# A change to a kernel

A Trainium2 kernel in raw Bass for eight cores. Each change is traced through the code before it is run; then its result is given, and at the end why.

## The inputs

From the reference program:

~~~python
kernel_name = 'mk_recurrent_d2_jaxref_r8_0ba7a1'
~~~

The reference program's inputs, by name, type and shape, before any split over the cores:

~~~text
L0_attn_x: float32 [4, 256, 512]
L0_attn_wq: float32 [512, 512]
L0_attn_wk: float32 [512, 512]
L0_attn_wv: float32 [512, 512]
L0_attn_wo: float32 [512, 512]
L0_ffn_gate_w: float32 [8, 512]
L0_ffn_gate_b: float32 [8]
L0_ffn_expert_w: float32 [8, 512, 512]
L0_ffn_expert_b: float32 [8, 512]
L1_attn_w_qkv: float32 [768, 512]
L1_attn_b_qkv: float32 [768]
L1_attn_w_dense: float32 [512, 512]
L1_attn_b_dense: float32 [512]
L1_ffn_router_w: float32 [4, 512]
L1_ffn_A: float32 [4, 16, 512]
L1_ffn_B: float32 [4, 512, 16]
~~~

## The kernel

This version passes the check below. Parts that the changes do not touch are left out, as marked.

~~~python
from collections import namedtuple
from contextlib import ExitStack
import numpy as np
import concourse.bass as bass
from concourse import mybir
from concourse.alu_op_type import AluOpType as ALU
F32 = mybir.dt.float32
F16 = mybir.dt.float16
BF16 = mybir.dt.bfloat16
U32 = mybir.dt.uint32
ACT = mybir.ActivationFunctionType
AX = mybir.AxisListType
CORES = 8
BATCH, SEQ, C = 4, 256, 512
P = 128
TILES = SEQ // P
CH = C // P
QT = (TILES, 1)
HEADS, HD = 32, 16
KV_HEADS = 8
GROUP = 4
PAIRS = GROUP // 2
GROUPS = HEADS // GROUP
BLK = 64
MAXROW = 3 * HD
FLAG = MAXROW + 2
BIG = 32768.0
VW = 2 * HD + 1
EXPERTS = 8
RANK, LORA = 16, 4
# ... lines 31 to 33 left out
STEPS = 3 * CH
FIRST = 5
WHOLE = 2
XS, WS = 16.0, 128.0
OUT = 1.0 / (XS * WS)
W_QKV0, W_QKV1 = 1536, 768
LATE = W_QKV0 // 512
UNITS = EXPERTS + 1
ROUTER_AT = EXPERTS
# ... lines 43 to 51 stand in the diff
    ctx = ExitStack()
    with ctx:
        def sb(name, shape, dt=F32):
            return ctx.enter_context(nc.sbuf_tensor(name, shape, dt))
        def ps(name, shape, dt=F32):
            return ctx.enter_context(nc.psum_tensor(name, shape, dt))
        w_all = sb("w_all", [P, EXPERTS, 2, CH, 512], F16)
        w_o0 = sb("w_o0", [P, 2, CH, C], F16)
        w_qkv1 = sb("w_qkv1", [P, 2, CH, W_QKV1], F16)
        w_o1 = sb("w_o1", [P, 2, CH, C], F16)
        w_small = sb("w_small", [P, 2, CH, W_SMALL], F16)
        w_b = sb("w_b", [P, 2, 512], F16)
        bias = sb("bias", [P, 2, 512], F16)
        slots = sb("slots", [P, SLOTS, SLOT])
        const = sb("const", [P, W_CONST])
# ... lines 67 to 73 stand in the diff
        upper = sb("upper", [P, P], F16)
        mask_qk = sb("mask_qk", [P, P], BF16)
        mask_kq = sb("mask_kq", [P, P], BF16)
        minus_half = sb("minus_half", [P, TILES])
        x0 = sb("x0", [P, TILES, C])
        xn = sb("xn", [P, TILES, C])
        ffn = sb("ffn", [P, TILES, C])
        th = xn
        result = ffn[:, 0, :]
        stats = sb("stats", [P, TILES, 6])
        mv = sb("mv", [P, TILES, 2])
        var_eps = sb("var_eps", [P, TILES])
        rstd = sb("rstd", [P, TILES])
        xT = sb("xT", [P, 2, CH, SEQ], F16)
        xT_at = nc.sbuf_base - 2 * CH * SEQ * 2
        xs = [[nc.alloc_sbuf_tensor_at(f"xs{i}{c}", [P, SEQ], F16, offset=xT_at + 2 * SEQ * (CH * i + c)) for c in range(CH)] for i in range(2)]
        x_nat = ffn[:].rearrange("p t n -> p (t n)").bitcast(F16).rearrange("p (i t n) -> p i t n", i=2, t=TILES)
        aT = [sb(f"aT{l}", [P, 2, CH, P * QT[l]], F16) for l in range(2)]
        qs = [sb(f"qs{l}", [P, QT[l], HEADS, BLK], F16) for l in range(2)]
        ks0, ks1 = sb("ks0", [P, TILES, HEADS, BLK], F16), sb("ks1", [P, TILES, KV_HEADS, 2, BLK], F16)
        ks = [ks0[:], ks1[:].rearrange("p t h r k -> p t (h r) k")]
        y_split = ks0[:].rearrange("p t h k -> p (t h k)")[:, 0:2 * TILES * C].rearrange("p (i t n) -> p i t n", i=2, t=TILES)
        vs = [sb("vs0", [P, TILES, HEADS, VW], F16), sb("vs1", [P, TILES, KV_HEADS, VW], F16)]
# ... lines 97 to 101 left out
        p32 = sb("p32", [P, 4 * 512])
        rot, cosx = p32, p32[:, W_QKV1:2 * W_QKV1]
        p_his = sb("p_his", [P, 2, 3 * 512], F16)
        p_hi = [p_his[:, i, :] for i in range(2)]
        x32T = p_his[:].rearrange("p i n -> p (i n)").bitcast(F32)[:, 0:CH * SEQ].rearrange("p (c n) -> p c n", c=CH)
        p_lo = sb("p_lo", [P, 3 * 512], F16)
# ... lines 108 to 110 left out
        recip = sb("recip", [P, TILES, GROUP])
# ... lines 112 to 116 left out
        chosen = sb("chosen", [P, TILES, EXPERTS], F16)
# ... lines 118 to 132 left out
        mid = sb("mid", [P, LORA * RANK])
# ... lines 134 to 139 left out
        psO = ps("psO", [P, 512])
        tT = psT[:, :].bitcast(F16)
        o_ps = psO[:, 0:TILES * GROUP * (HD + 1)].rearrange("p (t h v) -> p t h v", t=TILES, h=GROUP)
        both = """x_in xn bn mv var rstd xt_ps xt_hi xt_lo proj small rope v_hi v_lo qk_hi qk_again qk_lo cleared logits top top_at top_f
# ... lines 144 to 153 stand in the diff
        def block_of(e):
            return (e + LATE) % EXPERTS
        def weight(name, dst, src, at, width):
            step = SLOT // width
# ... lines 158 to 163 left out
        for part in range(3):
# ... lines 165 to 168 left out
        for e in range(EXPERTS):
            weight(f"exp{e}", w_all[:, block_of(e)], a["w_exp"][e], 0, 512)
        weight("o0", w_o0, a["w_o0"], 0, C)
        weight("kv1", w_qkv1, a["w_kv1"], 512, 256)
        weight("q1", w_qkv1, a["w_q1"], 0, 512)
# ... lines 174 to 182 stand in the diff
            return dst, slot[:, 0:dst.shape[2]]
# ... lines 184 to 190 stand in the diff
            def until(self, up_to):
                lo, self.count = self.count, max(self.count, up_to)
                return range(lo, self.count)
        def heads(x, lo, hi):
            return x[:, lo:hi].rearrange("p (h d) -> p h d", d=HD)
        def stacks(l, t, part):
            if part == 1:
                return ks0[:, t] if l == 0 else ks1[:, t]
            return qs[0][:, t] if l == 0 else qs[1][:, 0, part // 2 * HEADS // 2:(part // 2 + 1) * HEADS // 2]
        def stacked(l, part, lo, hi):
            src = heads(rot, lo, hi)
            return src.unsqueeze(2).broadcast_to([P, KV_HEADS, 2, HD]) if l == 1 and part == 1 else src
# ... lines 203 to 205 left out
        def number0(t, part):
            return TILES * part + t
        def done(l, t):
            return t + 1 if l == 0 else TILES - t
        def maxima_before(n):
# ... lines 211 to 256 stand in the diff
        K_AT = PAIRS * SEQ
        def turned_queries(l):
            w = P * QT[l]
# ... lines 260 to 262 left out
        def queries(x, pair):
            return qT[x.group % 2][:, pair, :] if x.layer == 0 else qT1[:, x.group, pair, :]
        def keys(x, pair):
# ... lines 266 to 292 left out
        def chunked(x):
            return x is not None and x.group % 2 == 1
        @block.sync
# ... lines 296 to 314 stand in the diff
            pool.affine_select(out=mask_qk[:], in_=mask_qk[:], compare_op=ALU.is_ge, fill=NEG, base=0,
                               pattern=[[-1, P]], channel_multiplier=1).then_inc(s["masks"], 1)
            pool.affine_select(out=mask_kq[:], in_=mask_kq[:], compare_op=ALU.is_ge, fill=NEG, base=0,
                               pattern=[[1, P]], channel_multiplier=-1).then_inc(s["masks"], 1)
# ... lines 319 to 326 left out
            def clear_keys():
                pool.wait_ge(s["expert"], UNITS)
                pool.memset(w_all[:, LATE].rearrange("p a c n -> p (a c n)").bitcast(F32), 0.0).then_inc(s["off_diag"], 1)
            clear(0)
            pool.iota(iota, [[int(XS), SEQ]], base=0, channel_multiplier=0, allow_small_or_imprecise_dtypes=True)
            pool.memset(upper[:], XS).then_inc(s["upper"], 1)
# ... lines 333 to 345 stand in the diff
                        m = number0(t, part)
                        lo, hi = 512 * m, 512 * (m + 1)
                    else:
                        m, lo, hi = PROJ1[t, part]
                    pool.wait_ge(s[f"qk_hi{l}"], m + 1)
                    dst, src, low = stacks(l, t, part), stacked(l, part, lo, hi), (2 if part == 1 else 1) * HD
                    pool.tensor_tensor(dst[..., low:low + HD], src, dst[..., 0:HD], ALU.subtract).then_inc(s[f"qk_lo{l}"], 1)
            def low_parts(x):
                w = low_share(x)
# ... lines 355 to 360 stand in the diff
                pool.wait_ge(s["gather"], 2)
                pool.memset(ffn[:], 0.0).then_inc(s["ffn_in"], 1)
                for x in these:
                    low_parts(x)
                clear_keys()
            def run1(these):
# ... lines 367 to 381 stand in the diff
                    act.activation(dst[:, 0], src, ACT.Copy, scale=WS).then_inc(s["w_hi"], 1)
            def job(bank, kind, *at):
                ps = bank_of[bank]
                half = ps.bitcast(F16)
                if kind in ("weights", "high"):
                    split(*at)
                elif kind == "turn":
                    l, t = at
                    act.wait_ge(s[f"xt_ps{l}"], done(l, t))
# ... lines 391 to 395 left out
                elif kind == "proj":
# ... lines 397 to 408 left out
                    elif part == 1:
                        act.wait_ge(s["proj1"], PROJ1[t, part][0] + 1)
                        act.activation(vs[1][:, t, :, 0:HD], heads(ps, 128, 256), ACT.Copy, scale=OUT).then_inc(s["v_hi1"], 1)
                elif kind == "stack":
                    l, t, part = at
                    if l == 0:
                        m = number0(t, part)
                        lo, hi = 512 * m, 512 * (m + 1)
                    else:
                        m, lo, hi = PROJ1[t, part]
# ... lines 419 to 429 stand in the diff
                        last = act.activation(xs[0][c][:], psBW[:, c // 2, SEQ * (c % 2):SEQ * (c % 2 + 1)], ACT.Copy)
                    last.then_inc(s["xs_hi"], 1)
                elif kind == "chosen":
                    act.wait_ge(s["chosen_T"], 1)
                    act.activation(permT[:], half[:, 0:TILES * SEQ].rearrange("p (t n) -> p t n", t=TILES), ACT.Copy, scale=XS * WS).then_inc(s["permT"], 1)
                    act.activation(chosenT[:], half[0:EXPERTS, TILES * SEQ:(TILES + 1) * SEQ], ACT.Copy, scale=XS).then_inc(s["chosenT"], 1)
                elif kind == "split_y":
                    t, = at
                    act.wait_ge(s["mixed"], UNITS - 1 + t)
                    act.activation(y_split[:, 0, t, :], ffn[:, t, :], ACT.Copy, scale=OUT).then_inc(s["y_hi"], 1)
# ... lines 440 to 461 left out
            def turned(x):
                act.wait_ge(s["t1"], x.n + 1)
                act.activation(qT[x.group % 2][:], turned_queries(x.layer), ACT.Copy)
                if x.n > 1:
                    act.wait_ge(s["st"], x.n - 1)
                dst, src = kT[x.group % 2], tT[:, K_AT:K_AT + PAIRS * SEQ].rearrange("p (j n) -> p j n", j=PAIRS)
                act.activation(dst[BLK:P, :, 1, :], src[BLK:P], ACT.Copy).then_inc(s["q_t"], 1)
# ... lines 469 to 471 left out
            def softmax(x, part):
                n, w = x.n, score_banks(x.layer)
                scale = HD ** -0.5 if x.layer == 0 else 1.0 / HD
                src = scores_place(x).rearrange("p a n -> p (a n)")
                if part == 0:
                    act.wait_ge(s["st"], n + 1)
                    if n > 1:
                        act.wait_ge(s["pv"], last_in_high_place(x))
                    act.activation(high_place(x), src, ACT.Exp, scale=scale).then_inc(s["p_hi"], 1)
                else:
                    if n:
                        act.wait_ge(s["p_lo"], last_in_place(x))
                    if last_in_place(x) > SHARED[0]:
                        act.wait_ge(s["p_lo_rest"], sum(m < last_in_place(x) for m in SHARED))
                    act.activation(exact_place(x), src, ACT.Exp, scale=scale).then_inc(s["p32"], 1)
            def chunk_hi(x):
                l, c = x.layer, x.group // 2
# ... lines 489 to 501 stand in the diff
                    if k + 2 < GROUPS:
                        turned(these[k + 2])
                    if k > 2 and k % 2 == 1:
# ... lines 505 to 516 stand in the diff
                for k in range(GROUPS + 1):
                    if k:
# ... lines 519 to 525 left out
                    for x in beside1.get(k, []) if k else []:
                        job(*x)
# ... lines 528 to 534 stand in the diff
                dve.wait_ge(s["const"], 16)
                dve.wait_ge(s[name], value)
            so_far = Pieces()
            def split(up_to):
                for i in so_far.until(up_to):
                    dst, src = piece(i)
                    dve.wait_ge(s["w_hi"], halves(i + 1))
                    dve.scalar_tensor_tensor(out=dst[:, 1], in0=src, scalar=WS, in1=dst[:, 0],
                                             op0=ALU.mult, op1=ALU.subtract).then_inc(s["w_lo"], 1)
# ... lines 544 to 551 left out
            def norm_x(l, t):
                dve.wait_ge(s[f"rstd{l}"], done(l, t))
                dve.tensor_scalar(xn[:, t, :], x0[:, t, :], mv[:, t, 0:1], rstd[:, t:t + 1],
                                  ALU.subtract, ALU.mult).then_inc(s[f"xn{l}"], 1)
# ... lines 556 to 610 left out
            def gates():
# ... lines 612 to 619 left out
                dve.tensor_scalar(r_gate[:], r_exp[:], r_rec[:, 0:1], LORA_SCALE * OUT * XS,
                                  ALU.mult, ALU.mult).then_inc(s["r_gate"], 1)
                dve.wait_ge(s["r_gate"], 1)
                dve.wait_ge(s["mid_raw"], 1)
                each = mid[:].rearrange("p (e r) -> p e r", e=LORA)
                dve.tensor_tensor(each, each, r_gate[:].unsqueeze(2).broadcast_to([P, LORA, RANK]), ALU.mult).then_inc(s["mid"], 1)
                dve.wait_ge(s["mid"], 1)
                dve.tensor_copy(mid16[:, 0, :], mid[:]).then_inc(s["mid_hi"], 1)
# ... lines 628 to 633 stand in the diff
                    dve.memset(ks[l][:, 1, :, FLAG], 0.0)
                    if l == 0:
                        dve.memset(qs[l][:, 0, :, FLAG], 0.0)
                    last_ = dve.memset(qs[l][:, QT[l] - 1, :, FLAG], BIG)
                last_.then_inc(s["flags"], 1)
            def job(bank, kind, *at):
# ... lines 640 to 647 stand in the diff
                    t, = at
                    norm_var(1, t, t + 1, done(1, t))
                elif kind == "norm1":
                    norm_x(1, *at)
                elif kind == "turn":
                    l, t = at
                    tok = slice(t * P, (t + 1) * P)
                    dve.wait_ge(s[f"xt_hi{l}"], done(l, t))
                    dve.scalar_tensor_tensor(out=xT[:, 1, :, tok], in0=ps.rearrange("p (c n) -> p c n", c=CH), scalar=XS,
                                             in1=xT[:, 0, :, tok], op0=ALU.mult, op1=ALU.subtract).then_inc(s[f"xt_lo{l}"], 1)
# ... lines 658 to 665 left out
                elif kind == "gather" and at[0] == 1:
                    dve.wait_ge(s["gather"], 2)
# ... lines 668 to 672 left out
                elif kind == "choose":
                    (choose, route)[at[0]]()
                elif kind == "split_y":
                    t, = at
# ... lines 677 to 682 stand in the diff
                    l, t, part = at
                    if l == 0 and part < 2:
                        m = number0(t, part)
                        dst = rot[:, 512 * m:512 * (m + 1)]
                        dve.wait_ge(s["rot"], number0(t, part) + 1)
                        dve.scalar_tensor_tensor(out=dst, in0=ps, scalar=rope0[:, t, 0:1], in1=dst,
                                                 op0=ALU.mult, op1=ALU.add).then_inc(s["rope0"], 1)
                    if l == 1:
                        n_h, half = KV_HEADS if part == 1 else HEADS // 2, HD // 2
                        w = HD * n_h
                        m, at_lo, at_hi = PROJ1[t, part]
                        dst = heads(rot, at_lo, at_hi)
# ... lines 695 to 697 left out
                        for lo in (0, half):
                            hi = half - lo
                            last_ = dve.tensor_tensor(dst[:, :, lo:lo + half], heads(ps, 0, w)[:, :, hi:hi + half],
# ... lines 701 to 739 left out
                    dve.tensor_tensor(x0[:, t, :], x0[:, t, :], ffn[:, t, :], ALU.add).then_inc(s["resid"], 1)
# ... lines 741 to 769 left out
                dve.tensor_copy(dst[0:BLK, :, 0, :], src[0:BLK]).then_inc(s["k_t"], 1)
# ... lines 771 to 780 left out
                    dve.tensor_reduce(out, src, AX.X, ALU.max, negate=True).then_inc(s["s_max"], 1)
            def outputs(x):
# ... lines 783 to 792 left out
                dst = attn[l][:, :, at:at + GROUP * HD].rearrange("p t (h d) -> p t h d", d=HD)
                dve.tensor_tensor(dst, o_ps[:, 0:w, :, 0:HD], recip[:, 0:w].unsqueeze(3).broadcast_to([P, w, GROUP, HD]),
                                  ALU.mult).then_inc(s[f"attn{l}"], 1)
            def low_rest(x):
                lo, hi = low_share(x), 512 * score_banks(x.layer)
                dve.wait_ge(s["p32"], x.n + 1)
                dve.wait_ge(s["pv"], last_low(x))
                dve.tensor_tensor(low_place(x)[:, lo:hi], exact_place(x)[:, lo:hi], high_place(x)[:, lo:hi],
                                  ALU.subtract).then_inc(s["p_lo_rest"], 1)
            def chunk_lo(x):
                l, c = x.layer, x.group // 2
                dve.wait_ge(s[f"at_hi{l}"], c + 1)
                dve.scalar_tensor_tensor(out=aT[l][:, 1, c, :], in0=turned_chunk(l), scalar=XS, in1=aT[l][:, 0, c, :],
                                         op0=ALU.mult, op1=ALU.subtract).then_inc(s[f"at_lo{l}"], 1)
            loaded = []
# ... lines 808 to 818 stand in the diff
                loaded.append(dve.value_load(first[0:1, 0:1], min_val=1, max_val=EXPERTS))
                for k in range(GROUPS):
# ... lines 821 to 829 left out
                    split(split_by[2 * k + 2])
                    job(0, "expert", k)
                    if k:
# ... lines 833 to 843 stand in the diff
                    if k + 1 < GROUPS:
                        maxima(these[k + 1])
# ... lines 846 to 852 left out
                    if k < GROUPS:
                        for x in beside1.get(k, []):
                            job(*x)
                outputs(these[GROUPS - 1])
# ... lines 857 to 884 stand in the diff
                at = slice(t * P, (t + 1) * P)
                steps = [(c, i, j) for c in range(CH) for i, j in ((0, 0), (0, 1), (1, 0))]
                for c, i, j in steps[slice(*part)]:
                    last_ = pe.matmul(out, lhs[:, i, c, at], w[:, j, c, lo:lo + out.shape[1]], start=start and (c, i, j) == steps[0],
                                      stop=(c, i, j) == steps[-1])
                return last_
            def whole_product(out, t):
                pe.wait_ge(s["x_32"], t + 1)
                at = slice(t * P, (t + 1) * P)
                for c in range(CH):
                    if c % 2 == 0:
                        pe.wait_ge(*staged(c // 2))
                    last_ = pe.matmul(out, x32T[:, c, at], piece(c // 2)[1][:, c % 2, :], start=c == 0, stop=c == CH - 1)
                return last_
            def unit_product(out, u):
# ... lines 900 to 902 left out
                for c, i, j in steps:
                    last_ = pe.matmul(out, xs[i][c][:, at], w[:, j, c, :], start=(c, i, j) == steps[0], stop=(c, i, j) == steps[-1])
# ... lines 905 to 916 left out
            def turn_qk(x):
                g, n = x.group, x.n
                if g == 0:
                    pe.wait_ge(s["qk_lo0"], 2 * TILES)
                    pe.wait_ge(s["qk_again0"], 2 * TILES)
                    pe.wait_ge(s["cleared0"], 1)
                    pe.wait_ge(s["flags"], 1)
                if n > 1:
                    pe.wait_ge(s["qm_t"], n - 1)
                turn_q(x)
                for t in range(TILES):
                    for j in range(PAIRS):
                        at, h = K_AT + j * SEQ + t * P, GROUP * g + 2 * j
                        last = pe.transpose(tT[:, at:at + P], ks0[:, t, h:h + 2, :].rearrange("p h k -> p (h k)"), ident16[:])
                last.then_inc(s["t1"], 1)
# ... lines 932 to 1054 left out
            def job(bank, kind, *at, lo=0, hi=STEPS):
# ... lines 1056 to 1066 left out
                if kind == "turn":
                    l, t = at
                    pe.wait_ge(s[f"xn{l}"], done(l, t))
                    for c in range(CH):
                        last_ = pe.transpose(ps[:, c * P:(c + 1) * P], xn[:, t, c * P:(c + 1) * P], ident32)
                    last_.then_inc(s[f"xt_ps{l}"], 1)
                elif kind == "small":
                    l, = at
                    pe.wait_ge(s["w_lo"], halves(until["small"]))
                    pe.wait_ge(s[f"xt_lo{l}"], TILES)
                    for i in range(QT[l]):
                        width = EXPERTS if l == 0 else W_SMALL - ROUTER_AT
                        last_ = product(ps[:, width * i:width * (i + 1)], xT, i + TILES - QT[l], w_small, (0, ROUTER_AT)[l])
                    last_.then_inc(s[f"small{l}"], 1)
                elif kind == "proj":
# ... lines 1082 to 1089 stand in the diff
                            last_.then_inc(s["v_ps"] if part == 2 else s["proj0"], 1)
                    else:
                        w, row, b_at, w_at = (256, B_KV, 0, 512) if part == 1 else (256, B_Q, 128 * part, 128 * part)
                        pe.wait_ge(s["w_lo"], halves(until["kv1" if part == 1 else "q1"]))
                        pe.wait_ge(s["xt_lo1"], done(1, t))
                        add_row(ps[:, 0:w], row, b_at)
                        product(ps[:, 0:w], xT, t, w_qkv1, w_at, start=False).then_inc(s["proj1"], 1)
                elif kind == "ranks":
                    pe.wait_ge(s["chosen"], 1)
# ... lines 1099 to 1106 left out
                    for k in range(TILES):
                        last_ = pe.matmul(ps[:, EXPERTS * TILES:EXPERTS * (TILES + 1)], ones[:], below[:, k, :], start=k == 0, stop=k == TILES - 1)
# ... lines 1109 to 1165 left out
                elif kind == "queries":
# ... lines 1167 to 1170 left out
                    for j in range(HEADS // 4):
                        h = HEADS // 2 * hf + 2 * j
                        last_ = pe.transpose(half[:, j * P:(j + 1) * P], qs[1][:, 0, h:h + 2, :].rearrange("p h k -> p (h k)"), ident16[:])
                    last_.then_inc(s["queries1"], 1)
                elif kind == "keys":
# ... lines 1176 to 1178 left out
                    for h in range(KV_HEADS // 2):
                        for t in range(TILES):
                            last_ = pe.transpose(half[:, h * SEQ + t * P:h * SEQ + (t + 1) * P],
                                                 ks1[:, t, KV_HEADS // 2 * hf + h].rearrange("p r k -> p (r k)"), ident16[:])
                    last_.then_inc(s["keys1"], 1)
                elif kind == "mid":
                    pe.wait_ge(s["mid_lo"], 1)
                    pe.wait_ge(s["p32"], TILES * GROUPS - 1)
                    pe.transpose(half[:, 0:P], mid16[:].rearrange("p a n -> p (a n)"), ident16[:]).then_inc(s["mid_ps"], 1)
                elif kind == "delta":
                    pe.wait_ge(s["w_lo"], halves(N))
                    pe.wait_ge(s["s_max"], maxima_before(TILES * GROUPS))
                    pe.wait_ge(s["midT"], 1)
                    for j in range(2):
                        last_ = pe.matmul(ps, midT[0:(P, P // 2)[j], :], w_b[0:(P, P // 2)[j], j, :], start=j == 0, stop=j == 1)
                    last_.then_inc(s["delta"], 1)
                elif kind == "out1":
                    pe.wait_ge(s["at_lo1"], hi // 3)
                    last_ = product(ps, aT[1], 0, w_o1, 0, start=False, part=(lo, hi))
                    if hi == STEPS:
# ... lines 1199 to 1212 stand in the diff
                    if k + 1 < GROUPS:
                        pe.wait_ge(s["k_t"], k + 2)
                    turn_q(these[k]).then_inc(s["t2"], 1)
                    if k + 1 < GROUPS:
                        scores(these[k + 1], 0, 2)
                    if k + 2 < GROUPS:
                        turn_qk(these[k + 2])
                    if k > 2 and k % 2 == 1:
                        turn_chunk(these[k - 2])
# ... lines 1222 to 1227 stand in the diff
                job(7, "expert", EXPERTS)
                values(these[GROUPS - 1])
                job(out0_bank(1), "out0", 1)
                turn_chunk(these[GROUPS - 1])
                job(y_bank(1), "y", 1)
            def run1(these):
                pe.wait_ge(s["at_lo0"], CH)
# ... lines 1235 to 1259 left out
                mid, delta = beside1[GROUPS]
# ... lines 1261 to 1267 left out
            def out1_bias(bank, _):
                pe.wait_ge(s["s_max"], maxima_before(TILES * GROUPS))
# ... lines 1270 to 1276 stand in the diff
    v = {k: np.asarray(w) for k, w in inputs.items()}
    rows = np.arange(W_QKV1).reshape(KV_HEADS, GROUP + 2, HD)
    order = np.concatenate([rows[:, :GROUP].ravel(), rows[:, GROUP].ravel(), rows[:, GROUP + 1].ravel()])
# ... lines 1280 to 1289 left out
    w_qkv1 = v["L1_attn_w_qkv"][order]
# ... lines 1291 to 1304 left out
    for core in range(CORES):
        b, half = divmod(core, TILES)
        tokens = np.arange(SEQ).reshape(TILES, P)[[1 - half, half]]
        t = tokens.astype(np.float32)[:, :, None]
        freq = (t * inv).astype(np.float32)
        tables = [np.concatenate([np.cos(t) * OUT, -np.sin(t) * OUT, np.sin(t) * OUT], axis=2),
# ... lines 1311 to 1317 stand in the diff
    nc = _bacc.Bacc("TRN2", target_bir_lowering=False, num_devices=1)
    aps = {name[3:]: nc.dram_tensor(name, x.shape, mybir.dt.from_np(x.dtype), kind="ExternalInput").ap() for name, x in in_maps[0].items()}
    aps["out"] = nc.dram_tensor("out", (P, C), F32, kind="ExternalOutput").ap()
# ... lines 1321 to 1323 left out
~~~

## The check

Each version is built for the chip and then run in the instruction-level simulator with its race detector on. The run must end, and the outputs must be finite and agree with the reference within bounds. A version can fail by a data race, a semaphore race, a deadlock, NaN or inf, wrong values, a read of memory that it has not written, or a refusal by the build. The simulator fills memory that was never written with NaN and refuses most reads of bytes that still belong to an earlier tile.

## Change 1, to the kernel above

~~~diff
--- before.py
+++ after.py
@@ -43,9 +43,9 @@
 A_AT = EXPERTS + LORA
 W_SMALL = A_AT + LORA * RANK
 SLOTS = 6
+EXTRA = 5
 SLOT = 1024
-ROPE0, COS1, SIN1, IOTA, SHUT, GATE_B, IDENT = 0, 6, 38, 70, 78, 79, 87
-W_CONST = IDENT + P
+ROPE0, COS1, SIN1, IOTA, SHUT, GATE_B, W_CONST = 0, 6, 38, 70, 78, 79, 87
 B_EXP, B_O, B_Q, B_KV = 0, 32, 64, 96
 Turn = namedtuple("Turn", "layer group n")
 def build(nc, a):
@@ -67,7 +67,8 @@
         rope0 = const[:, ROPE0:COS1].rearrange("p (t n) -> p t n", t=TILES)
         cos1 = const[:, COS1:SIN1].rearrange("p (t n) -> p t n", t=TILES)
         sin1 = const[:, SIN1:IOTA].rearrange("p (t n) -> p t n", t=TILES)
-        iota8, shut, gate_bias, ident32 = const[:, IOTA:SHUT], const[:, SHUT:GATE_B], const[:, GATE_B:IDENT], const[:, IDENT:W_CONST]
+        iota8, shut, gate_bias = const[:, IOTA:SHUT], const[:, SHUT:GATE_B], const[:, GATE_B:W_CONST]
+        ident32 = sb("ident32", [P, P])[:]
         ident16 = sb("ident16", [P, P], F16)
         identb = sb("identb", [P, P], BF16)
         ones = sb("ones", [P, P], F16)
@@ -144,10 +145,10 @@
             attn at_ps at_hi at_lo out th gated weighed"""
         one = """const x_32 x_out w_hi w_lo ones made masks rot cosx swap flags
             mid_raw chosen chosen_T chosenT permT ranks place slot_of early first perm upper nat_hi nat_lo gather xs_hi xs_lo sel twice apart mine ffn_in expert mixed y_hi y_lo y_ps resid
-            t1 q_t k_t s_ps s_max t2 qm_t st p32 p_hi p_lo p_lo_rest pv recip
+            t1 q_t k_t s_ps s_max t2 qm_t st p32 p_hi p_lo p_lo_rest pv recip ident
             r_bias r_exp r_first r_sel r_eg r_sum r_rec r_gate mid mid_hi mid_lo mid_ps midT delta v_ps final
             queries1 keys1 q_in k_in off_diag"""
-        names = one.split() + [n + l for n in both.split() for l in "01"] + [f"staged{i}" for i in range(SLOTS)]
+        names = one.split() + [n + l for n in both.split() for l in "01"] + [f"staged{i}" for i in range(SLOTS + EXTRA)]
         s = {n: ctx.enter_context(nc.semaphore("s_" + n)) for n in names}
         block = ctx.enter_context(nc.Block())
         pieces, until = [], {}
@@ -174,9 +175,19 @@
         weight("o1", w_o1, a["w_o1"], 0, C)
         small_weight("b", w_b[:], a["w_b"])
         N = len(pieces)
+        late = [w_o0[:].rearrange("p a c n -> p (a c n)").bitcast(F32), w_qkv1[:].rearrange("p a c n -> p (a c n)").bitcast(F32)]
+        def slot_no(i):
+            return i if i < SLOTS + EXTRA else (i - SLOTS - EXTRA) % SLOTS
+        def piece_ahead(i):
+            return i - SLOTS - EXTRA if i < 2 * SLOTS + EXTRA else i - SLOTS
+        def slot_at(n):
+            if n < SLOTS:
+                return slots[:, n, :]
+            half, n = (late[0], n - SLOTS) if n < SLOTS + 2 else (late[1], n - SLOTS - 2)
+            return half[:, SLOT * n:SLOT * (n + 1)]
         def piece(i):
             dst, src = pieces[i]
-            slot = slots[:, i % SLOTS, :]
+            slot = slot_at(slot_no(i))
             if len(dst.shape) == 4:
                 c, w = dst.shape[2:]
                 return dst, slot[:, 0:c * w].rearrange("p (c w) -> p c w", c=c)
@@ -184,7 +195,8 @@
         def halves(n):
             return n - WHOLE
         def staged(i):
-            return s[f"staged{i % SLOTS}"], 16 * (i // SLOTS + 1)
+            again = 0 if i < SLOTS + EXTRA else (i - SLOTS - EXTRA) // SLOTS + 1
+            return s[f"staged{slot_no(i)}"], 16 * (again + 1)
         split_by = [until["exp0"] + k for k in range(2 * GROUPS + 2)]
         class Pieces:
             count = WHOLE
@@ -211,46 +223,42 @@
             return 3 * min(n, GROUPS) + 2 * max(n - GROUPS, 0)
         def score_banks(l):
             return 3 if l == 0 else 2
-        W = [("weights", i) for i in range(N + 1)]
-        start = [("norm0", 0), ("norm0", 1), ("turn", 0, 0), ("turn", 0, 1), ("keep_warm", 3), ("flags",), ("natural",), W[4], ("proj", 0, 0, 0), W[5], ("proj", 0, 1, 0),
-                 ("stack", 0, 0, 0), W[6], ("small", 0), ("choose", 0), ("stack", 0, 1, 0), W[7], ("proj", 0, 0, 1), ("ranks",), W[8], ("proj", 0, 1, 1),
-                 ("stack", 0, 0, 1), W[9], ("proj", 0, 0, 2), ("stack", 0, 1, 1), ("proj", 0, 1, 2)]
-        lead = [("sel",), ("gather", 0), ("gather", 1)]
-        between = [("out0_rest", 1), ("gate", 1), ("out0", 0), ("y", 0), ("out0_rest", 0), ("weigh", 1), ("resid", 1), ("var", 1), ("gate", 0), ("weigh", 0), ("norm1", 1), ("resid", 0), ("var", 0),
-                   ("turn", 1, 1), ("keep_warm", 6), ("norm1", 0), ("high", until["o1"]), W[until["o1"] - 1], ("proj", 1, 1, 0), ("turn", 1, 0), ("stack", 1, 1, 0), ("proj", 1, 1, 1), ("high", N),
-                   ("proj", 1, 0, 1), ("stack", 1, 1, 1), ("stack", 1, 0, 1), ("queries", 0),
-                   ("proj", 1, 1, 2), ("keys", 0), ("small", 1), ("stack", 1, 1, 2), ("choose", 1)]
-        beside1 = {0: [(6, "keys", 1), (0, "queries", 1)], GROUPS - 2: [(0, "gates"), (0, "weights", until["o1"])], GROUPS - 1: [(0, "weights", N)], GROUPS: [(3, "mid"), (1, "delta")]}
+        start_pe = [("turn", 0, 0), ("turn", 0, 1), ("keep_warm", 2), ("proj", 0, 0, 0), ("proj", 0, 1, 0), ("small", 0), ("proj", 0, 0, 1), ("ranks",), ("proj", 0, 1, 1),
+                    ("proj", 0, 0, 2)]
+        start_act = [("turn", 0, 0), ("turn", 0, 1), ("weights", 4), ("proj", 0, 0, 0), ("weights", 5), ("proj", 0, 1, 0), ("weights", 7), ("proj", 0, 0, 1),
+                     ("stack", 0, 0, 0), ("stack", 0, 1, 0), ("proj", 0, 1, 1), ("stack", 0, 0, 1), ("stack", 0, 1, 1), ("proj", 0, 0, 2), ("weights", 8)]
+        start_dve = [("turn", 0, 0), ("flags",), ("turn", 0, 1), ("natural",), ("weights", 4), ("proj", 0, 0, 0), ("weights", 5), ("proj", 0, 1, 0), ("small", 0), ("choose", 0),
+                     ("weights", 7), ("proj", 0, 0, 1), ("ranks",), ("again", 0, 0), ("again", 1, 0), ("proj", 0, 1, 1), ("again", 0, 1), ("again", 1, 1), ("proj", 0, 0, 2), ("weights", 8)]
+        start_pool = [("natural",), ("stack", 0, 0, 0), ("stack", 0, 1, 0), ("stack", 0, 0, 1), ("stack", 0, 1, 1)]
+        between_pe = [("out0_rest", 1), ("y", 0), ("out0", 0), ("out0_rest", 0), ("turn", 1, 1), ("keep_warm", 4), ("proj", 1, 1, 0), ("turn", 1, 0), ("proj", 1, 1, 1),
+                      ("proj", 1, 0, 1), ("queries", 0), ("proj", 1, 1, 2), ("keys", 0), ("small", 1)]
+        between_act = [("gate", 1), ("gate", 0), ("turn", 1, 1), ("high", until["o1"] - 1), ("turn", 1, 0), ("stack", 1, 1, 0), ("proj", 1, 1, 1), ("proj", 1, 0, 1),
+                       ("stack", 1, 1, 1), ("stack", 1, 0, 1), ("queries", 0), ("proj", 1, 1, 2), ("keys", 0), ("stack", 1, 1, 2), ("high", N)]
+        between_dve = [("gate", 1), ("weigh", 1), ("resid", 1), ("var", 1), ("norm1", 1), ("gate", 0), ("weigh", 0), ("turn", 1, 1), ("resid", 0), ("var", 0), ("norm1", 0),
+                       ("proj", 1, 1, 0), ("turn", 1, 0), ("proj", 1, 1, 1), ("proj", 1, 0, 1), ("proj", 1, 1, 2), ("keys", 0), ("small", 1)]
+        between_pool = [("var", 1), ("var", 0), ("stack", 1, 1, 0), ("stack", 1, 1, 1), ("stack", 1, 0, 1), ("stack", 1, 1, 2)]
+        beside1 = {0: [(6, "keys", 1), (0, "queries", 1)], 2: [(0, "choose", 1)], GROUPS - 2: [(0, "gates"), (0, "weights", until["o1"])], GROUPS - 1: [(0, "weights", N)],
+                   GROUPS: [(3, "mid"), (1, "delta")]}
         end = [(2, "out1"), (2, "add")]
         bank_of = [psW, psS[:, 0, :], psS[:, 1, :], psB[:, 0, :], psB[:, 1, :], psB[:, 2, :], psO[:], psT[:]]
-        OFF_PE = ("high", "norm0", "flags", "natural", "norm1", "weigh", "var", "gate", "gates", "add", "weights", "stack", "resid", "choose", "split_y")
+        OFF_PE = ("gates", "add", "weights", "choose", "split_y")
         def on_pe(x):
             return x[0] not in OFF_PE
         def out0_bank(t):
             return (2, 1)[t]
         def y_bank(t):
             return (4, 3)[t]
-        def banked(jobs, order):
-            out, i = [], 0
-            for x in jobs:
-                if x[0] in ("out0", "out0_rest"):
-                    out.append((out0_bank(x[1]), *x))
-                    continue
-                if x[0] in ("y", "gate"):
-                    out.append((y_bank(x[1]), *x))
-                    continue
-                if x[0] == "gather":
-                    out.append(((3, 5)[x[1]], *x))
-                    continue
-                out.append((order[i % len(order)], *x))
-                i += on_pe(x)
-            return out
-        def program(job, run0, run1):
-            for x in banked(start, (0, 1, 6, 2, 4, 3, 5, 1, 6, 0, 2)):
-                job(*x)
+        START_BANK = {("turn", 0, 0): 0, ("turn", 0, 1): 1, ("proj", 0, 0, 0): 2, ("proj", 0, 1, 0): 4, ("small", 0): 3, ("proj", 0, 0, 1): 5, ("proj", 0, 1, 1): 6,
+                      ("ranks",): 2, ("proj", 0, 0, 2): 1, ("keep_warm", 2): 6}
+        BETWEEN_BANK = {("turn", 1, 1): 5, ("keep_warm", 4): 0, ("proj", 1, 1, 0): 6, ("turn", 1, 0): 0, ("proj", 1, 1, 1): 1, ("proj", 1, 0, 1): 2, ("queries", 0): 5,
+                        ("proj", 1, 1, 2): 6, ("keys", 0): 0, ("small", 1): 5, ("out0", 0): 2, ("out0", 1): 1, ("out0_rest", 0): 2, ("out0_rest", 1): 1,
+                        ("y", 0): 4, ("y", 1): 3, ("gate", 0): 4, ("gate", 1): 3}
+        def program(job, start, run0, between, run1):
+            for x in start:
+                job(START_BANK.get(x, 0), *x)
             run0(turns(0))
-            for x in banked(between, (5, 0, 6, 0, 1, 2, 5, 6, 0, 5)):
-                job(*x)
+            for x in between:
+                job(BETWEEN_BANK.get(x, 0), *x)
             run1(turns(1))
             for x in end:
                 job(*x)
@@ -296,19 +304,28 @@
         def _(sp):
             for t in range(TILES):
                 sp.dma_start(x0[:, t, :], a["x"][:, t, :]).then_inc(s[f"x_in{t}"], 16)
-            sp.dma_start(const[:], a["const"]).then_inc(s["const"], 16)
             for i in range(N):
-                if SLOTS <= i < SLOTS + WHOLE:
-                    sp.wait_ge(s["proj0"], TILES)
-                elif i >= SLOTS:
-                    sp.wait_ge(s["w_lo"], halves(i - SLOTS + 1))
+                if i == WHOLE:
+                    sp.dma_start(const[:], a["const"]).then_inc(s["const"], 16)
+                if i >= SLOTS + EXTRA:
+                    if piece_ahead(i) < WHOLE:
+                        sp.wait_ge(s["proj0"], TILES)
+                    else:
+                        sp.wait_ge(s["w_lo"], halves(piece_ahead(i) + 1))
                 sp.dma_start(piece(i)[1], pieces[i][1]).then_inc(staged(i)[0], 16)
             sp.wait_ge(s["final"], 1)
             sp.dma_start(a["out"], result).then_inc(s["x_out"], 16)
             sp.wait_ge(s["x_out"], 16)
         @block.gpsimd
         def _(pool):
+            pool.memset(ident32, 1.0).then_inc(s["ident"], 1)
             pool.memset(minus_half[:], -0.5).then_inc(s["masks"], 1)
+            pool.wait_ge(s["ident"], 1)
+            pool.affine_select(out=ident32, in_=ident32, compare_op=ALU.is_ge, fill=0.0, base=0,
+                               pattern=[[-1, P]], channel_multiplier=1).then_inc(s["ident"], 1)
+            pool.wait_ge(s["ident"], 2)
+            pool.affine_select(out=ident32, in_=ident32, compare_op=ALU.is_ge, fill=0.0, base=0,
+                               pattern=[[1, P]], channel_multiplier=-1).then_inc(s["ident"], 1)
             pool.memset(mask_qk[:], 0.0).then_inc(s["masks"], 1)
             pool.memset(mask_kq[:], 0.0).then_inc(s["masks"], 1)
             pool.wait_ge(s["masks"], 3)
@@ -333,13 +350,15 @@
             pool.wait_ge(s["upper"], 1)
             pool.affine_select(out=upper[:], in_=upper[:], compare_op=ALU.is_gt, fill=0.0, base=0,
                                pattern=[[1, P]], channel_multiplier=-1).then_inc(s["upper"], 1)
-            def rms(l, lo, hi, count):
-                pool.wait_ge(s[f"var{l}"], count)
-                pool.tensor_tensor(rstd[:, lo:hi], var_eps[:, lo:hi], minus_half[:, lo:hi], ALU.pow).then_inc(s[f"rstd{l}"], 1)
+            def rms(l, t):
+                pool.wait_ge(s[f"var{l}"], done(l, t))
+                pool.tensor_tensor(rstd[:, t:t + 1], var_eps[:, t:t + 1], minus_half[:, t:t + 1], ALU.pow).then_inc(s[f"rstd{l}"], 1)
             def job(_, kind, *at):
                 if kind == "var":
-                    t, = at
-                    rms(1, t, t + 1, done(1, t))
+                    rms(1, *at)
+                elif kind == "natural":
+                    pool.wait_ge(s["xn0"], TILES)
+                    pool.tensor_scalar(x_nat[:, 0], xn[:], XS, None, ALU.mult).then_inc(s["nat_hi"], 1)
                 elif kind == "stack":
                     l, t, part = at
                     if l == 0:
@@ -355,6 +374,8 @@
                 pool.wait_ge(s["p32"], x.n + 1)
                 if last_low(x):
                     pool.wait_ge(s["pv"], last_low(x))
+                else:
+                    pool.wait_ge(s["chosen_T"], 1)
                 pool.tensor_tensor(low_place(x)[:, 0:w], exact_place(x)[:, 0:w], high_place(x)[:, 0:w],
                                    ALU.subtract).then_inc(s["p_lo"], 1)
             def run0(these):
@@ -367,15 +388,17 @@
                 for x in these:
                     low_parts(x)
             for t in range(TILES):
-                rms(0, t, t + 1, t + 1)
+                rms(0, t)
             clear(1)
-            program(job, run0, run1)
+            program(job, start_pool, run0, between_pool, run1)
         @block.scalar
         def _(act):
             so_far = Pieces()
             def split(up_to):
                 for i in so_far.until(up_to):
                     act.wait_ge(*staged(i))
+                    if i == until[f"exp{EXPERTS - 1}"]:
+                        act.wait_ge(s["w_lo"], halves(SLOTS + EXTRA))
                     if i == until[f"exp{EXPERTS - LATE - 1}"]:
                         act.wait_ge(s["v_ps"], TILES)
                     dst, src = piece(i)
@@ -419,11 +442,9 @@
                     dst = stacks(l, t, part)
                     act.wait_ge(s[f"rope{l}"], m + 1)
                     act.activation(dst[..., 0:HD], stacked(l, part, lo, hi), ACT.Copy).then_inc(s[f"qk_hi{l}"], 1)
-                    j = 1 if part == 1 else 2
-                    act.activation(dst[..., j * HD:(j + 1) * HD], stacked(l, part, lo, hi), ACT.Copy).then_inc(s[f"qk_again{l}"], 1)
-                elif kind == "natural":
-                    act.wait_ge(s["xn0"], TILES)
-                    act.activation(x_nat[:, 0], xn[:], ACT.Copy, scale=XS).then_inc(s["nat_hi"], 1)
+                    if l == 1:
+                        j = 1 if part == 1 else 2
+                        act.activation(dst[..., j * HD:(j + 1) * HD], stacked(l, part, lo, hi), ACT.Copy).then_inc(s["qk_again1"], 1)
                 elif kind == "gather" and at[0] == 0:
                     act.wait_ge(s["gather"], 1)
                     for c in range(CH):
@@ -489,13 +510,12 @@
                 act.wait_ge(s[f"at_ps{l}"], c + 1)
                 act.activation(aT[l][:, 0, c, :], turned_chunk(l), ACT.Copy, scale=XS).then_inc(s[f"at_hi{l}"], 1)
             def run0(these):
+                job(3, "gather", 0)
                 turned(these[0])
-                for x in banked(lead, (2,)):
-                    job(*x)
+                split(split_by[0] - 1)
+                turned(these[1])
+                job(6, "proj", 0, 1, 2)
                 split(split_by[0])
-                turned(these[1])
-                job(6, "chosen")
-                split(split_by[1])
                 for k in range(GROUPS):
                     with_maxima(these[k])
                     split(split_by[2 * k + 2])
@@ -505,12 +525,13 @@
                         chunk_hi(these[k - 2])
                     softmax(these[k], 0)
                     softmax(these[k], 1)
+                    if k == 0:
+                        job(6, "chosen")
                     split(split_by[2 * k + 3])
                 job(0, "split_y", 0)
-                split(until["kv1"])
+                split(until["q1"])
                 job(0, "split_y", 1)
                 chunk_hi(these[GROUPS - 1])
-                split(until["q1"])
             def run1(these):
                 for x in beside1[0]:
                     job(*x)
@@ -528,7 +549,7 @@
                 chunk_hi(these[GROUPS - 1])
             act.wait_ge(s["masks"], 1)
             act.activation(r_bias[:], minus_half[:, 0:1], ACT.Exp)
-            program(job, run0, run1)
+            program(job, start_act, run0, between_act, run1)
         @block.vector
         def _(dve):
             def wait_alone(name, value):
@@ -628,6 +649,7 @@
                 dve.wait_ge(s["mid_hi"], 1)
                 dve.tensor_tensor(mid16[:, 1, :], mid[:], mid16[:, 0, :], ALU.subtract).then_inc(s["mid_lo"], 1)
             def flags():
+                dve.wait_ge(s["const"], 16)
                 for l in range(2):
                     n_k = (HEADS, 2 * KV_HEADS)[l]
                     dve.tensor_copy(ks[l][:, 0, :, FLAG], shut.broadcast_to([P, n_k]))
@@ -640,8 +662,6 @@
                 ps = bank_of[bank]
                 if kind == "weights":
                     split(*at)
-                elif kind == "norm0":
-                    norm_x(0, *at)
                 elif kind == "flags":
                     flags()
                 elif kind == "var":
@@ -677,6 +697,12 @@
                     dve.wait_ge(s["y_hi"], t + 1)
                     dve.scalar_tensor_tensor(out=y_split[:, 1, t, :], in0=ffn[:, t, :], scalar=OUT, in1=y_split[:, 0, t, :],
                                              op0=ALU.mult, op1=ALU.subtract).then_inc(s["y_lo"], 1)
+                elif kind == "again":
+                    t, part = at
+                    m = number0(t, part)
+                    dst, j = stacks(0, t, part), 1 if part == 1 else 2
+                    dve.wait_ge(s["qk_hi0"], m + 1)
+                    dve.tensor_copy(dst[..., j * HD:(j + 1) * HD], dst[..., 0:HD]).then_inc(s["qk_again0"], 1)
                 elif kind == "gates":
                     gates()
                 elif kind == "proj":
@@ -808,11 +834,12 @@
             def in_second(u):
                 return (EXPERTS - loaded[0] + u) & EXPERTS
             def run0(these):
+                job(2, "sel")
+                job(5, "gather", 1)
                 k_turned(these[0])
-                for x in banked(lead, (2,)):
-                    job(*x)
                 maxima(these[0], 0, 2)
                 k_turned(these[1])
+                job(6, "proj", 0, 1, 2)
                 maxima(these[0], 2, 3)
                 split(split_by[0])
                 dve.wait_ge(s["first"], 1)
@@ -833,11 +860,12 @@
                         outputs(these[k - 1])
                 low_rest(these[GROUPS - 1])
                 job(0, "split_y", 0)
+                split(until["q1"] - 1)
                 job(7, "expert", EXPERTS)
                 job(0, "split_y", 1)
                 outputs(these[GROUPS - 1])
+                split(until["q1"])
                 chunk_lo(these[GROUPS - 1])
-                split(until["q1"] - 1)
             def run1(these):
                 maxima(these[0])
                 for k in range(GROUPS + 1):
@@ -857,28 +885,29 @@
                 for x in beside1[GROUPS]:
                     job(*x)
                 chunk_lo(these[GROUPS - 1])
+            dve.memset(ones[:], XS).then_inc(s["ones"], 1)
             for i in range(2):
                 dve.memset(kT[i][BLK:P, :, 0, :], 0.0)
                 dve.memset(kT[i][0:BLK, :, 1, :], 0.0)
             for l in range(2):
                 dve.memset(vs[l][:, :, :, HD:HD + 1], 1.0)
             dve.memset(logits[1][:, :, LORA:8], NEG)
-            dve.memset(ones[:], XS).then_inc(s["ones"], 1)
+            dve.wait_ge(s["ident"], 3)
+            dve.tensor_copy(ident16[:], ident32)
+            dve.tensor_copy(identb[:], ident32).then_inc(s["made"], 1)
             for t in range(TILES):
                 dve.wait_ge(s[f"x_in{t}"], 16)
                 norm_stats(0, t)
                 norm_var(0, t, t + 1, t + 1)
-            dve.wait_ge(s["const"], 16)
-            dve.tensor_copy(ident16[:], ident32)
-            dve.tensor_copy(identb[:], ident32).then_inc(s["made"], 1)
-            program(job, run0, run1)
+                norm_x(0, t)
+            program(job, start_dve, run0, between_dve, run1)
         @block.tensor
         def _(pe):
             def keep_warm(out, n):
                 for _ in range(n):
                     pe.matmul(out, ones[:], ones[:].unsqueeze(1).broadcast_to([P, GROUP, P]), start=True, stop=True)
             pe.wait_ge(s["ones"], 1)
-            keep_warm(psO[:], 12)
+            keep_warm(psO[:], 10)
             pe.wait_ge(s["made"], 1)
             pe.wait_ge(s["masks"], 5)
             def product(out, lhs, t, w, lo, start=True, part=(0, STEPS)):
@@ -1082,8 +1111,12 @@
                     l, t, part = at
                     if l == 0:
                         if part:
-                            pe.wait_ge(s["w_lo"], halves(until[f"qkv0_{part}"]))
-                            last_ = product(ps, xT, t, w_all[:, part], 0, part=(lo, hi))
+                            for at_lo, at_hi, late_ in ((0, STEPS // 2, 1), (STEPS // 2, STEPS, 0)):
+                                if lo <= at_lo and at_hi <= hi:
+                                    pe.wait_ge(s["w_lo"], halves(until[f"qkv0_{part}"] - late_))
+                                    if part == 1:
+                                        pe.wait_ge(s["xt_lo0"], t + 1)
+                                    last_ = product(ps, xT, t, w_all[:, part], 0, part=(at_lo, at_hi))
                         else:
                             last_ = whole_product(ps, t)
                         if hi == STEPS:
@@ -1199,14 +1232,16 @@
                         last_.then_inc(s["out1"], 1)
             loaded = []
             def run0(these):
-                turn_qk(these[0])
-                for x in banked(lead, (2,)):
-                    job(*x)
+                job(2, "sel")
+                job(3, "gather", 0)
+                job(5, "gather", 1)
                 pe.wait_ge(s["first"], 1)
                 loaded.append(pe.value_load(first[0:1, 0:1], min_val=1, max_val=EXPERTS))
+                turn_qk(these[0])
+                job(6, "proj", 0, 1, 2, hi=STEPS // 2)
                 scores(these[0], 0, 2)
                 turn_qk(these[1])
-                job(6, "chosen")
+                job(6, "proj", 0, 1, 2, lo=STEPS // 2)
                 scores(these[0], 2, 3)
                 for k in range(GROUPS):
                     pe.wait_ge(s["s_max"], maxima_before(k + 1))
@@ -1222,6 +1257,8 @@
                     scores_t(these[k])
                     if k + 1 < GROUPS:
                         scores(these[k + 1], 2, 3)
+                    if k == 0:
+                        job(6, "chosen")
                     job(0, "expert", k)
                     if k:
                         values(these[k - 1])
@@ -1270,7 +1307,7 @@
                 add_row(bank_of[bank], B_O)
             def job_or_rest(bank, kind, *at):
                 job(bank, kind, *at, lo=STEPS - 3 if kind == "out1" else 0)
-            program(job_or_rest, run0, run1)
+            program(job_or_rest, start_pe, run0, between_pe, run1)
 def kernel(**inputs):
     import concourse.bacc as _bacc
     from concourse.bass_utils import run_bass_kernel_spmd as _run
@@ -1311,7 +1348,7 @@
                   np.concatenate([np.cos(freq), np.cos(freq)], axis=2) * OUT,
                   np.concatenate([-np.sin(freq), np.sin(freq)], axis=2) * OUT]
         tables = [w.transpose(1, 0, 2).reshape(P, -1) for w in tables]
-        tables += [np.tile(np.arange(8), (P, 1)), np.full((P, 1), 0.0 if half else -BIG), np.tile(v["L0_ffn_gate_b"], (P, 1)), np.eye(P)]
+        tables += [np.tile(np.arange(8), (P, 1)), np.full((P, 1), 0.0 if half else -BIG), np.tile(v["L0_ffn_gate_b"], (P, 1))]
         in_maps.append({"x": v["L0_attn_x"][b][tokens].transpose(1, 0, 2),
                         "const": np.concatenate([w.astype(np.float32) for w in tables], axis=1), **shared})
     in_maps = [{"in_" + name: np.ascontiguousarray(x) for name, x in m.items()} for m in in_maps]
~~~

### Trace

1. Hunks in order.
- Constants: `EXTRA = 5`; IDENT leaves const.
- `ident32` becomes its own tensor; new semaphore `ident`; `staged` grows to 11.
- `slot_at`, `slot_no`, `piece_ahead`: five extra staging slots inside `w_o0` and `w_qkv1`; `staged` recounted.
- Job lists become one list per engine; banks come from `START_BANK` and `BETWEEN_BANK`. `("proj", 0, 1, 2)` leaves `start`; `choose 1` moves to `beside1[2]`.
- SP: const DMA after two pieces; refill waits rewritten.
- Pool: builds `ident32`; `natural` moves to Pool; `low_parts` gains a `chosen_T` wait.
- Act: guard on the first `o0` piece; layer-0 `again` leaves; `run0` reordered, with gather first and `proj 0 1 2` and `chosen` later.
- DVE: `flags` waits const; `again` job; preamble reordered; `run0` reordered.
- PE: part products halved; `run0` reordered.
- Host: `np.eye` dropped.

2. Do the extra slots fit? `w_o0` is 2*4*512*2 = 8192 bytes, that is 2048 F32 or two slots. `w_qkv1` is 2*4*768*2 = 12288 bytes, or three slots. Slots 6,7 and 8,9,10 map to offsets 0,1 and 0,1,2 of 1024. They fit.

3. Are the refill counts right? Piece 11 has `slot_no` 0, `piece_ahead` 0, and `staged` 16*(1+1) = 32. Piece 17 has slot 0, ahead 11, 48. Pieces 11 and 12 wait `proj0` ≥ 2, which the two part-0 products on PE raise first. Piece 13 waits `halves(3)` = 1, the low half of piece 2. The counts agree.

4. Can `o0`, `kv1` and `q1` overwrite staged pieces 6 to 10 too early? `i == until["exp7"]` is the first `o0` piece, and Act then waits `s["w_lo"], halves(SLOTS + EXTRA)` = 9, which covers pieces 2 to 10. DVE raises that count many groups earlier, so there is neither an overwrite nor a deadlock there.

5. Identity: memset raises `ident` to 1, then the selects (p-j ≥ 0, then j-p ≥ 0) raise it to 2 and 3, with waits 1 and 2 between. DVE waits 3 before `ident16` and `identb`, and PE waits `made`. Every reader is behind the last select.

6. Const: the old `made` came after DVE's const wait, so PE and what followed it inherited that order. Now only `flags()` has the printed wait. DVE's own `rope0` read comes after `flags`. Whether Act reads const in its layer-0 `proj` branch, and behind what wait, lies in lines 397 to 408; this stays undecided.

7. Layer-0 repeats: DVE `again` waits `s["qk_hi0"], m + 1` and copies `dst[..., 0:HD]` to block j. The order is m = 0, 1, 2, 3, giving four increments, and `turn_qk` waits `2 * TILES` = 4. Values equal the old second Act copy, since both are the F16 rounding of `rot`. Closed.

8. Halved products: steps are c-major, so the first 6 of 12 use chunks 0 and 1, the first piece of a part (SLOT // 512 = 2 chunks). `halves(until - 1)` covers it, `start` is only on step 0 and `stop` on step 11. Bank 6 keeps its accumulation, and `v_ps` is raised only when `hi == STEPS`. The weight side holds.

9. What does the deferred product read on its other side? `product(ps, xT, t, w_all[:, part], 0, ...)` reads `lhs[:, i, c, at]`, that is xT at `[:, i, c, 128:256]`. Next, xT's other users: `xT_at = nc.sbuf_base - 2 * CH * SEQ * 2`, directly after xT is allocated. xT takes 2*4*256*2 = 4096 bytes per partition, exactly the amount subtracted. `xs[i][c]` sits at `xT_at + 512 * (4i + c)`, 512 bytes long: the same bytes as `xT[:, i, c, :]`. The gathered expert input therefore replaces xT.

10. Who writes xs, and when? Act's `run0` begins with `job(3, "gather", 0)`: `act.wait_ge(s["gather"], 1)`, then for c in 0..3 `act.activation(xs[0][c][:], psBW[...], ACT.Copy)`, then `xs_hi`. The printed wait names only `gather`. DVE's gather job 1 waits `gather` ≥ 2; its body is left out, but by its place it makes the low half.

Before the change all six `proj` jobs stood in `start`, ahead of gather on PE, so xT's last layer-0 readers came before `gather` could be raised.

11. PE's `run0` now runs: sel, gather 0, gather 1, wait `first`, `turn_qk(these[0])`, then `job(6, "proj", 0, 1, 2, hi=STEPS // 2)`. That first half reads xT at (c, i) = (0,0), (0,0), (0,1), (1,0), (1,0), (1,1). Once PE's gather 0 raises the semaphore, Act may write `xs[0][0]` and `xs[0][1]`.

Is there a wait on PE between? `turn_qk(0)` waits `qk_lo0`, `qk_again0`, `cleared0` and `flags`. The first two trace back to Act's stack jobs in `start_act`, which precede Act's gather copies. `first` must be raised before DVE's `k_turned(0)` and names no xs copy. The product itself waits `w_lo` on `until["qkv0_2"] - 1`, pieces already split in `start`. None of these orders the reads against Act's writes.

12. Could the opposite order be held, with Act waiting for the product? Act's printed wait on `v_ps` guards only `until[f"exp{EXPERTS - LATE - 1}"]`, a weight block, and comes later. So Act's write of `xs[0][0]` and `xs[0][1]` and PE's read of the same bytes are unordered both ways. The overview page of the Trainium skill says that engines run in parallel and that unsynchronised access to the same memory is a hazard.

13. The second half fares no better. `job(6, "proj", 0, 1, 2, lo=STEPS // 2)` follows `scores(these[0], 0, 2)`; if that waits for the turned queries, which Act makes after its gather copy, chunks 2 and 3 certainly hold gathered tokens instead of xT. The values of tile 1 would then be wrong even on a quiet schedule.

14. Remaining places. `chosen` moves behind the first softmax; Act copies it before its k = 1 work, and Pool's new `chosen_T` wait holds back `p_lo`. Pool's `natural` waits `xn0` ≥ 2 and reads SBUF only, so it is legal there. `choose 1` at k = 2 precedes `gates` at k = 6. DVE's and PE's start orders match without a cycle. Lines 1056 to 1066 of PE's `job` are left out; a wait there could end the race but could not restore xT.

15. Weighing: the deferred `proj 0 1 2` reads xT after gather has been released to overwrite those bytes as xs. Its first half is unordered with Act's copies, which the race detector would meet during the run, before outputs are compared. Wrong values rank second, and an unordered const read, resting on left-out lines, third with the same letter as the first. The forecast is a data race on xT/xs.

Verdict before the run: it fails with a data race (chance of passing: 6 in 100).

### Result

The version failed with a data race.

~~~text
RaceCondition: Single-core race (core 0)
READ(xT) without proper synchronization with prior op WRITE(xs00_49) which is Activation instruction #25, but this READ is only synchronized with Activation instructions through #22.
Prior Instruction I-281 : ACT Activation wait:S[s_gather]>=1 out=[dt.float16@xs00_49_set:[[256, 128], [1, 256]]] in=[dt.float32@psBW_set:[[2048, 128], [1, 256]], 0, 1, 0] func=ActivationFunctionType.Copy 
Current Instruction I-1327 :  PE Matmult wait:S[s_w_lo]>=4 out=[dt.float32@psO_set:[[512, 128], [1, 512]]] in=[dt.float16@w_all_set+8192:[[32768, 128], [1, 512]], dt.float16@xT_set+128:[[2048, 128], [1, 128]]] start_tensor_calc=True stop_tensor_calc=False tile_size=(128, 128) tile_position=(0, 0) 
~~~

## Trying a fix

Steps 9 to 12 found it: the matmul I-1327, waiting only s_w_lo>=4, reads xT+128 for tile 1 after Activation #25, I-281, released by s_gather>=1, may write xs00_49 there. Both halves must precede PE's gather 0; after sel, that semaphore orders them and still leaves the product outside start.

~~~diff
--- before.py
+++ after.py
@@ -1234,4 +1234,5 @@
             def run0(these):
                 job(2, "sel")
+                job(6, "proj", 0, 1, 2)
                 job(3, "gather", 0)
                 job(5, "gather", 1)
@@ -1239,8 +1240,6 @@
                 loaded.append(pe.value_load(first[0:1, 0:1], min_val=1, max_val=EXPERTS))
                 turn_qk(these[0])
-                job(6, "proj", 0, 1, 2, hi=STEPS // 2)
                 scores(these[0], 0, 2)
                 turn_qk(these[1])
-                job(6, "proj", 0, 1, 2, lo=STEPS // 2)
                 scores(these[0], 2, 3)
                 for k in range(GROUPS):
~~~

Every layer-0 read of xT now precedes the gather increments on PE, so neither set of copies can overtake it. The weight counts were already met for tile 0, v_ps still reaches 2, and bank 6 lies outside the gather's likely banks. No cycle appears, since the earlier bank 6 user is drained in the start lists. The left-out bank waits, and a later race that this one hid, remain the risk; a pass is somewhat more likely. Chance of passing: 66 in 100.

The patched version failed with a data race.

~~~text
RaceCondition: Single-core race (core 0)
READ(w_o1) without proper synchronization with prior op WRITE(w_o1) which is DVE instruction #235, but this READ is only synchronized with DVE instructions through #227.
Prior Instruction I-1113 : DVE TensorScalarPtr wait:S[s_w_hi]>=28 out=[dt.float16@w_o1_set+2048:[[4096, 128], [1, 1024]]] in=[dt.float32@slots_set:[[6144, 128], [1, 1024]], 128, dt.float16@w_o1_set:[[4096, 128], [1, 1024]]] op0=AluOpType.mult reverse0=False op1=AluOpType.subtract reverse1=False apply_transpose=False is_tensor_scalar_addr=False is_scalar_tensor_tensor=True is_tensor_tensor_scan=False negate_second_output=False  update:S[s_w_lo]++1
[cut]
~~~

### A second try, on top of the first

The run has passed the xT read, so the first fault is gone and another shows. DVE #235, I-1113, waits s_w_hi>=28; halves(i + 1) = 28 gives i = 29, the first o1 piece, whose low half of chunks 0 and 1 begins at w_o1_set+2048. The reader's line is cut; it is likely a PE out1 matmul, whose branch waits at_lo1 and no w_lo. The change dropped W[until["o1"] - 1] from between. DVE's run0 stops at until["q1"] and between_dve splits nothing, so #235 now falls in beside1[GROUPS - 2], too late for a reader ordered only through #227. Restore that entry after norm1 0: Act's high precedes its turn 1 0, and DVE's later xt_lo1 orders PE behind the write. A longer PE wait could meet left-out run1 work and deadlock.

~~~diff
--- before.py
+++ after.py
@@ -236,4 +236,5 @@
                        ("stack", 1, 1, 1), ("stack", 1, 0, 1), ("queries", 0), ("proj", 1, 1, 2), ("keys", 0), ("stack", 1, 1, 2), ("high", N)]
         between_dve = [("gate", 1), ("weigh", 1), ("resid", 1), ("var", 1), ("norm1", 1), ("gate", 0), ("weigh", 0), ("turn", 1, 1), ("resid", 0), ("var", 0), ("norm1", 0),
+                       ("weights", until["o1"] - 1),
                        ("proj", 1, 1, 0), ("turn", 1, 0), ("proj", 1, 1, 1), ("proj", 1, 0, 1), ("proj", 1, 1, 2), ("keys", 0), ("small", 1)]
         between_pool = [("var", 1), ("var", 0), ("stack", 1, 1, 0), ("stack", 1, 1, 1), ("stack", 1, 0, 1), ("stack", 1, 1, 2)]
~~~

DVE splits exactly piece 29 before turn 1 0, and the PE products wait xt_lo1 = 2 afterwards. Act raises w_hi to 28 right after turn 1 1, which DVE has already served, so no cycle arises; SP's refill of piece 29 needs only w_lo 22. Piece 30 stays at GROUPS - 2 as in the passing kernel. Little of run1 was changed, so remaining risk is modest: a later fault in the moved choose 1 or in values. Chance of passing: 82 in 100.

The patched version passed the check.

The run confirms that both reported races are gone in the simulator; the patched version was not run on a chip. The product and piece 29 regain real order. "Both halves must precede PE's gather 0" is stricter than the rule: while xs stays at `xT_at`, every layer-0 read of xT must end before the copies into xs write its bytes. Program order ahead of PE's gather gives that, and a wait on `v_ps` before the copies would too, if nothing that the product needs waited for those copies. Given up is the later place of the two halves, behind the gather. The reader in the second report is cut, so that it is PE's `out1` matmul is inferred: its printed branch reads `w_o1` and waits for `at_lo1` alone, but where `run1` issues it is left out. A `w_lo` wait in PE's `out1` branch is another place to mend; its deadlock was a guess at left-out lines of `run1`.

## Why change 1 failed

Two rules decide the case. The Trainium skill's overview page calls unsynchronised access to the same memory a real hazard; both races stand on a chip too.

For the alias, protection came from program order on PE: all six layer-0 `proj` jobs stood in `start`, ahead of the gather in `lead` that releases Act. The tensor-engine page says that matmuls complete in program order.

For the second fault, a reader without its own wait on a weight's split depends on the split's place in the job list. `between` used to carry `W[until["o1"] - 1]` for DVE, ahead of its `turn 1 0` of the layer-1 input, and PE's waits on that turn covered the split as well. The per-engine lists kept a `high` entry for Act, which splits piece 29 there, and dropped DVE's split of it.

The trace in hindsight. The forecast was right about the first fault, and steps 9 to 12 decided it. One sentence of step 6 is false: `flags()` is not the only place with a printed const wait, since DVE's `wait_alone` also has `dve.wait_ge(s["const"], 16)`. The forecast does not rest on it.

Step 14 went through the remaining places and missed the `weights` entry absent from `between_dve`, the second fault.

Step 13 rested on the left-out body of `scores`, and step 10 on the left-out DVE gather body; the first report names neither the second half nor DVE's copy. Step 6's doubt about Act reading const lay in left-out lines. The patched version leaves that code as it was, and its run reported no race there. The wrong values of step 13 cannot arise in the patched version, since the whole product precedes the gather.

To carry over. When a job is moved later past a step that fills a buffer allocated at another tensor's offset, check every read of that tensor in the moved job, and find the wait that orders it against the writer of the alias. When one shared job list is split per engine, tick off each old entry for every engine that served it, and look for readers that had no wait of their own.
